# A change to a kernel

A Trainium2 kernel in raw Bass. Each change is traced through the code before it is run; then its result is given, and at the end why.

## The inputs

From the reference program:

~~~python
kernel_name = 'mk_decoder_postln_d2_seqx_r8_2ffb65'
~~~

The reference program's inputs, by name, type and shape:

~~~text
x: float32 [2, 256, 512]
ctx_4096: float32 [2, 512, 512]
mask_1x1xSxS2_ff0: float32 [1, 1, 256, 512]
L0_attn_wq: float32 [4096, 512]
L0_attn_wk: float32 [1024, 512]
L0_attn_wv: float32 [1024, 512]
L0_attn_wo: float32 [512, 4096]
L0_xattn_x1_scale: float32 [1]
L0_xattn_x1_zp: float32 [1]
L0_xattn_x2_scale: float32 [1]
L0_xattn_x2_zp: float32 [1]
L0_ffn_W_res: float32 [16, 512]
L0_ffn_W_pre: float32 [4, 512]
L0_ffn_W_post: float32 [4, 512]
L0_ffn_H_res_base: float32 [4, 4]
L0_ffn_H_pre_base: float32 [4]
L0_ffn_H_post_base: float32 [4]
L0_ffn_gate: float32 [1]
L0_ffn_W_branch: float32 [128, 128]
L1_attn_Wq: float32 [4096, 512]
L1_attn_Wk: float32 [1024, 512]
L1_attn_Wv: float32 [1024, 512]
L1_attn_Wo: float32 [512, 4096]
L1_attn_Wg: float32 [4096, 512]
L1_attn_Win: float32 [32, 512]
L1_attn_dt_bias: float32 [32]
L1_attn_A_log_bias: float32 [32]
L1_attn_gnorm_w: float32 [128]
L1_xattn_Wq: float32 [4096, 512]
L1_xattn_Wk: float32 [1024, 512]
L1_xattn_Wv: float32 [1024, 512]
L1_xattn_Wo: float32 [512, 4096]
L1_xattn_q_norm_w: float32 [128]
L1_xattn_k_norm_w: float32 [128]
L1_ffn_weight: float32 [512, 512]
L1_ffn_bias: float32 [512]
L1_ffn_lora_A: float32 [3, 16, 512]
L1_ffn_lora_B: float32 [3, 512, 16]
L1_ffn_lora_start_indices: int32 [4]
~~~

## The kernel

This version passes the check below. Parts that the changes do not touch are left out, as marked.

~~~python
from contextlib import ExitStack
import math
import concourse.bass as bass
from concourse import mybir
F32 = mybir.dt.float32
F32R = mybir.dt.float32r
BF16 = mybir.dt.bfloat16
I32 = mybir.dt.int32
ALU = mybir.AluOpType
ACT = mybir.ActivationFunctionType
AX = mybir.AxisListType
P = 128
B, L, D = 2, 256, 512
T = B * L
NT = T // P
KC = D // P
C = 512
CT = C // P
HD = 128
NG, GH = 8, 4
STEPS = GH * B
# ... lines 22 to 25 left out
SINK_BLOCK = 10
TAU = 0.1
STREAMS = 4
LORA, RANK = 3, 16
ROUND = 12582912.0
def decoder_kernel(nc, a, out):
    sems = {}
    with ExitStack() as ctx:
# ... lines 34 to 39 left out
        def sem(name):
            if name not in sems:
                sems[name] = ctx.enter_context(nc.semaphore(name))
            return sems[name]
        def due(value):
            return not isinstance(value, int) or value > 0
        x = sb("x", [P, NT, D])
        xT = sb("xT", [P, KC, T])
        wq = [sb(f"wq{i}", [P, KC, GH * HD]) for i in range(2)]
        wkv = [sb(f"wkv{i}", [P, KC, 2 * HD]) for i in range(2)]
        wo = [sb(f"wo{i}", [P, GH, D]) for i in range(2)]
        wg = [sb(f"wg{i}", [P, KC, GH * HD]) for i in range(2)]
        qT = [sb(f"qT{i}", [P, GH, T]) for i in range(2)]
        kT = [sb(f"kT{i}", [P, B * C]) for i in range(2)]
# ... lines 54 to 56 left out
        logit = [sb(f"logit{i}", [P, 2, C]) for i in range(2)]
        prob = [sb(f"prob{i}", [P, 2, C]) for i in range(2)]
        probT = [sb(f"probT{i}", [P, CT, L]) for i in range(2)]
        ident = sb("ident", [P, P])
# ... lines 61 to 65 left out
        rmax = [sb(f"rmax{i}", [P, 8]) for i in range(2)]
        rsum = [sb(f"rsum{i}", [P, 8]) for i in range(2)]
# ... lines 68 to 71 left out
        bank = [ctx.enter_context(nc.psum_tensor(f"bank{i}", [P, 512], F32)) for i in range(8)]
        q2 = sb("q2", [P, B * CT, D])
        quant = sb("quant", [P, 6])
        wmix = sb("wmix", [P, KC, 24])
        base = sb("base", [P, 24])
        gate = sb("gate", [P, 4])
# ... lines 78 to 101 left out
        low = sb("low", [64, T])
# ... lines 103 to 107 left out
        def groups(engine, body, count=NG):
# ... lines 109 to 121 left out
        def rope_psum_copies(eng, l, g, j, src):
            eng.wait_ge(sem(f"{l}_proj"), 5 * g + j + 1)
            if due(5 * g + j - 1):
                eng.wait_ge(sem(f"{l}_rope"), 5 * g + j - 1)
            eng.activation(tmp[j % 2][:, :], src[:, :], ACT.Copy)
            eng.activation(tmp[2 + j % 2][0:64, :], src[64:128, :], ACT.Copy)
            eng.activation(tmp[2 + j % 2][64:128, :], src[0:64, :], ACT.Copy).then_inc(sem(f"{l}_unproj"), 1)
        def rope_sin_part(eng, l, g, j):
            eng.wait_ge(sem(f"{l}_unproj"), 5 * g + j + 1)
            if due(5 * g + j - 1):
                eng.wait_ge(sem(f"{l}_rope"), 5 * g + j - 1)
            eng.tensor_tensor(halves(tmp[4 + j % 2]), halves(tmp[2 + j % 2]), per_batch(sin),
                              ALU.mult).then_inc(sem(f"{l}_sinp"), 1)
        def rope_sum(eng, l, g, j, dst):
            eng.wait_ge(sem(f"{l}_unproj"), 5 * g + j + 1)
            eng.tensor_tensor(halves(tmp[j % 2]), halves(tmp[j % 2]), per_batch(cos),
                              ALU.mult).then_inc(sem(f"{l}_cosp"), 1)
            eng.wait_ge(sem(f"{l}_cosp"), 5 * g + j + 1)
            eng.wait_ge(sem(f"{l}_sinp"), 5 * g + j + 1)
            eng.tensor_tensor(dst, tmp[j % 2][:, :], tmp[4 + j % 2][:, :],
                              ALU.add).then_inc(sem(f"{l}_rope"), 1)
        def halves(t):
            return t[:, :].rearrange("p (b l) -> p b l", b=B)
        def per_batch(t):
            return t[:, :].unsqueeze(1).broadcast_to([P, B, L])
# ... lines 147 to 151 left out
        def split(pool, high, low, t, ready):
            one = ones[:, 0:1].broadcast_to([P, t.shape[2]])
            for c in range(t.shape[1]):
                last = pool.tensor_tensor(high[:, c, :], t[:, c, :], one, ALU.mult)
            last.then_inc(sem("split"), 1)
            pool.wait_ge(sem("split"), ready - 1)
            for c in range(t.shape[1]):
                last = pool.tensor_tensor(low[:, c, :], t[:, c, :], high[:, c, :].bitcast(F32), ALU.subtract)
            last.then_inc(sem("split"), 1)
        def project_split(eng, dst, w, cols, rhs, done):
            for c in range(KC):
                last = product(eng, dst, (w[0][:, c, cols], w[1][:, c, cols]), (rhs[0][c][:, :], rhs[1][c][:, :]),
                               c == 0, c == KC - 1)
            last.then_inc(sem(done), 1)
        def out_split(eng, l, dst, t, heads, w):
            cols = slice(t * P, (t + 1) * P)
            for h in heads:
                last = product(eng, dst[:, :], (att_high[:, h, cols], att_low[:, h, cols]),
                               (w[0][:, h, :], w[1][:, h, :]), h == 0, h == GH - 1)
            if heads[-1] == GH - 1:
                last.then_inc(sem(f"{l}_out"), 1)
        def residual_add(eng, l, g, t, src):
            eng.wait_ge(sem(f"{l}_out"), 4 * g + t + 1)
            if due(4 * (g - 1) + t + 1):
                eng.wait_ge(sem(f"{l}_added"), 4 * (g - 1) + t + 1)
            eng.tensor_tensor(x[:, t, :], x[:, t, :], src[:, :], ALU.add).then_inc(sem(f"{l}_added"), 1)
        OUT_BANKS = [3, 4, 1, 0]
        def l0_load_group(sp, g, p):
# ... lines 180 to 185 stand in the diff
        att_low = over("att_low", [P, GH, T], "attT1")
        wq_high = [over(f"wq_high{i}", [P, KC, GH * HD], f"wg{i}") for i in range(2)]
        wq_low = [over(f"wq_low{i}", [P, KC, GH * HD], f"wq{i}") for i in range(2)]
        wo_low = [over(f"wo_low{i}", [P, GH, D], f"wo{i}") for i in range(2)]
        l0_wo_high = over("l0_wo_high", [P, GH, D], "wg1")
        l0_wk = [over(f"l0_wk{i}", [P, KC, HD], f"kT{i}", T * 4) for i in range(2)]
        l0_xT = ([over(f"l0_xT_high{c}", [P, T], host, at) for c, (host, at) in
                  enumerate((("sig0", 0), ("sig1", 0), ("amask", 0), ("amask", C * 4)))],
# ... lines 194 to 236 stand in the diff
                    pe.matmul(dst[:, 0:P], q0, k0, start=True, stop=False)
                    pe.matmul(dst[:, 0:P], identb[:, :], causal[:, :], start=False, stop=True)
                    pe.matmul(dst[:, P:3 * P], q1, kT[p][:, b * L:(b + 1) * L], start=True, stop=False,
                              skip_group_check=True)
# ... lines 241 to 313 stand in the diff
            def value(n, p):
# ... lines 315 to 421 stand in the diff
                        dve.wait_ge(sem("l0_exp"), 8 * g + s - 1)
# ... lines 423 to 489 stand in the diff
                   .then_inc(sem("low_part"), 1)
            for c in range(KC):
                dve.wait_ge(sem("high_part"), KC + c + 1)
                dve.tensor_tensor(wq_low[0][:, c, :], wq[0][:, c, :], wq_high[0][:, c, :].bitcast(F32),
# ... lines 494 to 505 stand in the diff
            for t in range(NT + 1):
                if t < NT:
                    add(t)
                if t:
                    dve.wait_ge(sem(done), before + t)
                    dve.bn_stats(stat[:, t - 1, :], x[:, t - 1, :]).then_inc(sem("ln_stat"), 1)
        def ln_vector(dve, n):
            for t in range(NT):
                dve.wait_ge(sem("ln_stat"), 2 * NT * n + t + 1)
                dve.bn_aggr(mv[:, t, :], stat[:, t, :]).then_inc(sem("ln_stat"), 1)
            dve.wait_ge(sem("ln_stat"), 2 * NT * (n + 1))
            dve.tensor_scalar(lnr[:, 0, :], mv[:, :, 1], LN_EPS, None, ALU.add).then_inc(sem("ln_var"), 1)
            dve.wait_ge(sem("ln_rstd"), n + 1)
            for t in range(NT):
                dve.tensor_scalar(x[:, t, :], x[:, t, :], mv[:, t, 0:1], lnr[:, 1, t:t + 1],
                                  ALU.subtract, ALU.mult).then_inc(sem("ln_x"), 1)
# ... lines 522 to 525 left out
        def ln_tensor(pe, n):
            for t in range(NT):
                pe.wait_ge(sem("ln_x"), NT * n + t + 1)
                for c in range(KC):
                    last = pe.transpose(bank[TURN_BANKS[t]][:, c * P:(c + 1) * P], x[:, t, c * P:(c + 1) * P],
                                        ident[:, :])
                last.then_inc(sem("ln_turn"), 1)
        def ln_split(dve, n):
            for t in range(NT):
                dve.wait_ge(sem("ln_xT"), NT * n + t + 1)
                cols = slice(t * P, (t + 1) * P)
                dve.tensor_tensor(xT_low[:, :, cols],
                                  bank[TURN_BANKS[t]][:, :].rearrange("p (c t) -> p c t", c=KC),
                                  xT_high[:, :, cols].bitcast(F32), ALU.subtract).then_inc(sem("low_part"), 1)
        def ln_scalar(act, n, high=None):
            for t in range(NT):
                act.wait_ge(sem("ln_turn"), NT * n + t + 1)
                dst = xT[:, :, t * P:(t + 1) * P] if high is None else high[:, :, t * P:(t + 1) * P]
                act.activation(dst,
                               bank[TURN_BANKS[t]][:, :].rearrange("p (c t) -> p c t", c=KC), ACT.Copy)\
                   .then_inc(sem("ln_xT"), 1)
        def fake_quant(eng, t, k, done, seen=0):
            s, z, r = quant[:, 2 * k:2 * k + 1], quant[:, 2 * k + 1:2 * k + 2], quant[:, 4 + k:5 + k]
            src, dst = t if isinstance(t, tuple) else (t, t)
            for n, (a0, a1, o0, o1) in enumerate(((r, z, ALU.mult, ALU.add), (0.0, 255.0, ALU.max, ALU.min),
                                                  (ROUND, ROUND, ALU.add, ALU.subtract),
                                                  (z, s, ALU.subtract, ALU.mult))):
                if n:
                    if due(seen + n):
                        eng.wait_ge(sem(done), seen + n)
                eng.tensor_scalar(dst, src if n == 0 else dst, a0, a1, o0, o1).then_inc(sem(done), 1)
# ... lines 557 to 567 left out
        def cross_tensor(pe):
            q1 = attT[0]
            pe.wait_ge(sem("quant_c"), 4 * B * CT)
# ... lines 571 to 599 left out
        def step(dve, ins):
            tally[0] += 1
            ins.then_inc(sem("vector_step"), 1)
            dve.wait_ge(sem("vector_step"), tally[0])
# ... lines 604 to 609 left out
        def mix_vector(dve):
# ... lines 611 to 628 left out
            dve.tensor_tensor(e, pp, mb, ALU.subtract).then_inc(sem("soft_in"), 1)
            z4, t4, h4 = rows4(zlog[:, :, :]), rows4(ztmp[:, :, :]), rows4(hres[:, :, :])
            step(dve, dve.tensor_scalar(zlog[:, :, :], mix[:, :, 0:16], 1.0 / TAU, None, ALU.mult))
            for side in range(2):
                src = z4 if side == 0 else h4
# ... lines 634 to 637 left out
                dve.tensor_tensor(t4, src, wide(mx), ALU.subtract).then_inc(sem("sink_in"), 1)
                dve.wait_ge(sem("sink_exp"), side + 1)
                t_lines = t4 if side == 0 else rows4(ztmp[:, :, :], True)
                dve.tensor_reduce(vec4(zsm[:, 2, :]), t_lines, AX.X, ALU.add).then_inc(sem("sink_sum"), 1)
# ... lines 642 to 657 left out
            first = SINK_BLOCK - 1
# ... lines 659 to 679 left out
            done = [0] * NT
            def stats(t):
                dve.wait_ge(sem("mixed"), done[t])
                dve.bn_stats(stat[:, t, :], x[:, t, :]).then_inc(sem("ln_stat"), 1)
            for t in range(NT):
# ... lines 685 to 687 left out
                at = [0] * STREAMS
                for j in range(STREAMS):
# ... lines 690 to 696 left out
                    for i in range(STREAMS):
                        acci = acc[:, i * P:(i + 1) * P]
                        h = hres[:, t, i * 4 + j:i * 4 + j + 1]
                        if due(at[i]):
                            dve.wait_ge(sem("mixed"), at[i])
# ... lines 702 to 712 left out
        def sink_rounds(eng, who, r0, n, h4=None, over_rows=None, over_cols=None):
            for k in range(n):
                for side in range(2):
# ... lines 716 to 731 left out
                    eng.tensor_reduce(vec4(zsm[:, 2 + side, :]), lines, AX.X, ALU.add).then_inc(sem("norm4"), 1)
# ... lines 733 to 735 left out
                    eng.reciprocal(factor, zsm[:, 2 + side, :]).then_inc(sem("norm4"), 1)
                    eng.wait_ge(sem("norm4"), 3 * half_step + 2)
                    eng.tensor_tensor(h4, h4, wide(factor), ALU.mult).then_inc(sem("norm4"), 1)
        def sink_scalar(act):
# ... lines 740 to 742 left out
            act.activation(gate[:, 1:2], gate[:, 1:2], ACT.Exp).then_inc(sem("soft_exp"), 1)
# ... lines 744 to 787 left out
        def low_weights(eng, done, high, low, t):
            for c in range(KC):
                last = eng.tensor_tensor(low[:, c, :], t[:, c, :], high[:, c, :].bitcast(F32), ALU.subtract)
            last.then_inc(sem(done), 1)
# ... lines 792 to 810 left out
        def dt_turn(pe):
            pe.wait_ge(sem("dt_vector"), 4)
            for n in range(10):
                src, at = ((row(6), n * P), (row(5), (n - 4) * P), (row(7), (n - 8) * L))[(n >= 4) + (n >= 8)]
                last = pe.transpose(bank[5][:, n * 32:(n + 1) * 32], src[:, at:at + P], ident[0:32, 0:32])
            last.then_inc(sem("dt_turn"), 1)
        def dt_scalar(act):
# ... lines 818 to 820 left out
            for c in range(KC):
                act.activation(xT_high[:, c, :], xT[:, c, :], ACT.Copy).then_inc(sem("high_part"), 1)
# ... lines 823 to 827 left out
            for b in range(B):
                last = act.activation(row(7)[:, b * L:b * L + P], row(6)[:, b * L:b * L + P], ACT.Exp, scale=-1.0,
                                      bias=row(6)[:, b * L + P - 1:b * L + P])
# ... lines 831 to 834 left out
        def dt_vector(dve):
            dve.wait_ge(sem("dt_scalar"), 1)
            step(dve, dve.tensor_scalar(hvec[:, 3:4], hvec[:, 2:3], -1.0, None, ALU.mult))
            for c in range(KC):
                dve.wait_ge(sem("high_part"), L1_HIGH + 2 + c + 1)
                dve.tensor_tensor(l1_xT[1][c], xT[:, c, :], l1_xT[0][c].bitcast(F32), ALU.subtract)\
                   .then_inc(sem("low_part"), 1)
# ... lines 842 to 864 left out
        def l1_load_keys(sp, g, p):
            if due(g - 1):
                sp.wait_ge(sem("l1_kvdone"), g - 1)
            sp.dma_start(wkv[p][:, :, :], weights_of("l1_wkv", g)).then_inc(sem(f"l1_wkv{p}"), 16)
        def l1_load_queries(sp, g):
            if due(5 * g):
                sp.wait_ge(sem("l1_proj"), 5 * g)
            sp.dma_start(wq[0][:, :, :], weights_of("l1_wq", g)).then_inc(sem("l1_wq0"), 16)
# ... lines 873 to 876 left out
        def l1_load_outputs(sp, g):
            if due(4 * g):
                sp.wait_ge(sem("l1_out"), 4 * g)
            sp.dma_start(wo[0][:, :, :], weights_of("l1_wo", g)).then_inc(sem("l1_wo0"), 16)
# ... lines 881 to 886 left out
        def l1_load_rows(sp, g, p):
            for b in range(B):
                if due(2 * (g - 1)):
                    sp.wait_ge(sem("l1_dexp"), 2 * (g - 1))
                src = a["g_rows"][bass.ds(GH * g, GH), b * L:(b + 1) * L]
                sp.dma_start(grow(b, p), src.unsqueeze(0).broadcast_to([P, GH, L])).then_inc(sem(f"l1_rows{b}{p}"), 16)
        def l1_tensor(pe):
            def body(g, p):
# ... lines 895 to 911 left out
                def scores(b):
                    for n, (kt, qt) in enumerate(((0, 0), (0, 1), (1, 1))):
                        if due(6 * g + 3 * (b - 1) + n + 1):
                            pe.wait_ge(sem("l1_w"), 6 * g + 3 * (b - 1) + n + 1)
                        pe.matmul(bank[3 + n][:, :], kT[p][:, b * L + kt * P:b * L + (kt + 1) * P],
                                  qT[p][:, :, b * L + qt * P:b * L + (qt + 1) * P], start=True, stop=True)\
                          .then_inc(sem("l1_score"), 1)
# ... lines 919 to 935 left out
                    pe.wait_ge(sem("att_low"), L1_ATT + 4 * g + n)
# ... lines 937 to 941 left out
                    pe.wait_ge(sem("att_low"), L1_ATT + 4 * g + t + 1)
                    out_split(pe, "l1", bank[L1_OUT[t]], t, [0, 1, 2, 3], (l1_wo_high, wo_low[0]))
                pe.wait_ge(sem("split"), L0_SPLIT + 4 * g + 2)
# ... lines 945 to 948 left out
                pe.wait_ge(sem("att_low"), L1_ATT + 4 * g)
# ... lines 950 to 954 left out
                pe.wait_ge(sem("split"), L0_SPLIT + 4 * g + 3)
# ... lines 956 to 961 left out
                pe.wait_ge(sem("split"), L0_SPLIT + 4 * g + 4)
# ... lines 963 to 975 left out
                pe.wait_ge(sem("low_part"), L1_LOW + KC + g + 1)
# ... lines 977 to 985 left out
            pe.wait_ge(sem("low_part"), L1_LOW + KC)
            groups(nc.tensor, body)
        def l1_scalar(act):
            def body(g, p, last_group):
# ... lines 990 to 997 left out
                def sigmoid(t):
# ... lines 999 to 1002 left out
                    at = 3 * (4 * g + t)
# ... lines 1004 to 1016 left out
                def headed(n):
                    act.wait_ge(sem("l1_zturn"), 4 * g + n + 1)
                    if due(4 * g):
                        act.wait_ge(sem("l1_out"), 4 * g)
                    act.activation(att_high[:, :, n * P:(n + 1) * P],
                                   bank[2][:, :].rearrange("p (h t) -> p h t", h=GH), ACT.Copy,
                                   scale=dvec[:, 0:1]).then_inc(sem("l1_headed"), 1)
# ... lines 1024 to 1091 left out
        def l1_vector(dve):
            def body(g, p, last_group):
# ... lines 1094 to 1133 left out
                def rest(n):
                    dve.wait_ge(sem("l1_headed"), 4 * g + n + 1)
                    at = (slice(None), slice(None), slice(n * P, (n + 1) * P))
                    dve.scalar_tensor_tensor(att_low[at], bank[2][:, :].rearrange("p (h t) -> p h t", h=GH),
                                             dvec[:, 0:1], att_high[at].bitcast(F32), ALU.mult, ALU.subtract)\
                       .then_inc(sem("att_low"), 1)
# ... lines 1140 to 1179 left out
        KV_BANKS = [2, 7]
# ... lines 1181 to 1218 left out
        def kv_copy(act, unit):
# ... lines 1220 to 1224 left out
            src = bank[KV_BANKS[n % 2]][:, :].rearrange("p (t c) -> p t c", t=2)
# ... lines 1226 to 1259 left out
        def x_tensor(pe):
            def query(n, p, h):
                if h == 0:
                    pe.wait_ge(sem("split"), x_wq_ready(n))
# ... lines 1264 to 1287 left out
            def body(g, p, last_group):
# ... lines 1289 to 1292 left out
                def scores(s):
# ... lines 1294 to 1319 left out
                        pe.wait_ge(sem("att_low"), X_LOW + 8 * g + s - 1)
# ... lines 1321 to 1349 left out
                pe.wait_ge(sem("split"), x_wo_ready(g, last_group))
                pe.wait_ge(sem("x_scaled"), 16 * g + 16)
                pe.wait_ge(sem("att_low"), X_LOW + 8 * g + 6)
# ... lines 1353 to 1355 left out
                pe.wait_ge(sem("att_low"), X_LOW + 8 * g + 8)
# ... lines 1357 to 1401 left out
                def exps(s):
                    act.wait_ge(sem("x_max"), 8 * g + s + 1)
                    if due(16 * g + 2 * (s - 1)):
                        act.wait_ge(sem("x_turn"), 16 * g + 2 * (s - 1))
                    for c in range(2):
                        last = act.activation(prob[s % 2][:, c, :], logit[s % 2][:, c, :], ACT.Exp,
                                              bias=rmax[s % 2][:, c:c + 1], accum_out=rsum[s % 2][:, c:c + 1])
                    last.then_inc(sem("x_exp"), 1)
                def turned(s):
                    if due(8 * g + s - 1):
                        act.wait_ge(sem("x_value"), 8 * g + s - 1)
                    for half_ in range(2):
                        act.wait_ge(sem("x_turn"), 16 * g + 2 * s + half_ + 1)
                        act.activation(probT[s % 2][:, 2 * half_:2 * half_ + 2, :].rearrange("p a b -> p (a b)"),
                                       bank[5 + half_][:, :], ACT.Copy).then_inc(sem("x_turned"), 1)
                def headed(s):
                    h, b = s // B, s % B
                    if s == 0:
                        if due(4 * g):
                            act.wait_ge(sem("x_out"), 4 * g)
                    act.wait_ge(sem("x_value"), 8 * g + s + 1)
                    act.activation(att_high[:, h, b * L:(b + 1) * L], bank[VALUE_BANKS[s % 2]][:, 0:L],
                                   ACT.Copy).then_inc(sem("x_headed"), 1)
# ... lines 1425 to 1521 left out
                def normalise(s):
                    dve.wait_ge(sem("x_exp"), 8 * g + s + 1)
                    dve.reciprocal(rsum[s % 2][:, 2:4], rsum[s % 2][:, 0:2]).then_inc(sem("x_recip"), 1)
                    dve.wait_ge(sem("x_recip"), 8 * g + s + 1)
                    for c in range(2):
                        last = dve.tensor_scalar(prob[s % 2][:, c, :], prob[s % 2][:, c, :],
                                                 rsum[s % 2][:, 2 + c:3 + c], None, ALU.mult)
                    last.then_inc(sem("x_norm"), 1)
# ... lines 1530 to 1534 left out
                                      ALU.subtract).then_inc(sem("att_low"), 1)
# ... lines 1536 to 1583 left out
                pe.wait_ge(sem("low"), 2)
# ... lines 1585 to 1599 left out
                                  sel[:, b:b + 1], None, ALU.mult).then_inc(sem("low"), 1)
# ... lines 1601 to 1609 left out
            sp.dma_start(xT[:, :, :], a["xT"]).then_inc(sem("ld_xT"), 16)
# ... lines 1611 to 1617 left out
                sp.dma_start(dst, a[name].broadcast_to([P, dst.shape[1]])).then_inc(sem("ld_small"), 16)
            for dst, name in ((wmix[:, :, :], "wmix"), (branch[:, :], "branch"), (eye4[:, :], "eye4")):
                sp.dma_start(dst, a[name]).then_inc(sem("ld_small"), 16)
# ... lines 1621 to 1627 left out
            sp.wait_ge(sem("l0_score"), 8 * NG)
            sp.wait_ge(sem("l0_out"), 4 * NG)
# ... lines 1630 to 1720 left out
            pe.wait_ge(sem("low_part"), L1_LOW + KC + NG + NT)
# ... lines 1722 to 1742 left out
def kernel(**inputs):
# ... lines 1744 to 1761 left out
    key = np.where(rows < 35, 0.5, np.where(rows < 107, 1.5, 1.0)).astype(f32)
    first = np.where(rows[:P, None] >= 107, key[None, :P], f32(1.0))
# ... lines 1764 to 1811 left out
    aps["g_rows"] = nc.dram_tensor("g_rows", (NG * GH, T), mb.dt.float32, kind="Internal").ap()
# ... lines 1813 to 1818 left out
~~~

## The check

Each version is built for the chip and then run in the instruction-level simulator with its race detector on. The run must end, and the outputs must be finite and agree with the reference within bounds. A version can fail by a data race, a semaphore race, a deadlock, NaN or inf, wrong values, a read of memory that it has not written, or a refusal by the build. The simulator fills memory that was never written with NaN and refuses most reads of bytes that still belong to an earlier tile.

## Change 1, to the kernel above

~~~diff
--- before.py
+++ after.py
@@ -180,6 +180,8 @@
             for name, dst, used, per in (("wkv", wkv, "kvdone", 1), ("wq", wq, "proj", 5), ("wo", wo, "out", 4)):
                 if due(per * (g - 1)):
                     sp.wait_ge(sem(f"l0_{used}"), per * (g - 1))
+                if name == "wkv" and due(5 * g - 9):
+                    sp.wait_ge(sem("l0_proj"), 5 * g - 9)
                 sp.dma_start(dst[p][:, :, :], a[f"l0_{name}"][bass.ds(g, 1)].rearrange("a p c n -> (a p) c n"))\
                   .then_inc(sem(f"l0_{name}{p}"), 16)
         att_high = over("att_high", [P, GH, T], "attT0")
@@ -194,43 +196,51 @@
                  [over(f"l0_xT_low{c}", [P, T], host, C * 4)
                   for c, host in enumerate(("logit0", "logit1", "prob0", "prob1"))])
         def l0_wk_ready(n):
-            return 2 if isinstance(n, int) and n == 0 else 6 * n - 2
-        def l0_wo_ready(g, last):
-            return 46 if last else 6 * g + 8
-        L0_SPLIT = 46
+            return 2 * n + 2
+        def l0_wq_chunk(n, c):
+            return 2 * KC * (n - 1) + c + 1
+        def l0_wo_chunk(g, c, last):
+            return KC * (2 * g + (0 if last else 1)) + c + 1
+        L0_SPLIT = 2 * NG
+        L0_LATE = [3, 4]
+        def l0_step(p, s):
+            return (p, s // GH, s % GH) if s >= 0 else (1 - p, 1, STEPS + s - GH)
         def l0_tensor(pe):
-            def loads(n, p):
-                return 8 * (n - p) + 16
-            def key(n, p):
+            def key(n, freed):
                 pe.wait_ge(sem("split"), l0_wk_ready(n))
-                if due(5 * n):
-                    pe.wait_ge(sem("l0_unproj"), 5 * n)
-                project_split(pe, bank[0][:, :], l0_wk, slice(0, HD), l0_xT, "l0_proj")
-            def value(n, p):
-                pe.wait_ge(sem(f"l0_wkv{p}"), loads(n, p))
-                if due(8 * (n - 1)):
-                    pe.wait_ge(sem("l0_headed"), 8 * (n - 1))
-                for t in range(NT):
+                if freed:
+                    pe.wait_ge(sem(freed[0]), freed[1])
+                project_split(pe, bank[1][:, :], l0_wk, slice(0, HD), l0_xT, "l0_proj")
+            def value(n, p, tiles):
+                if tiles[0] == 0:
+                    pe.wait_ge(sem(f"l0_wkv{p}"), 8 * (n - p) + 16)
+                    if due(5 * n - 1):
+                        pe.wait_ge(sem("l0_unproj"), 5 * n - 1)
+                for t in tiles:
                     for c in range(KC):
-                        last = pe.matmul(bank[2][:, t * P:(t + 1) * P], xT[:, c, t * P:(t + 1) * P],
+                        last = pe.matmul(bank[6][:, t * P:(t + 1) * P], xT[:, c, t * P:(t + 1) * P],
                                          wkv[p][:, c, HD:2 * HD], start=(c == 0), stop=(c == KC - 1))
-                last.then_inc(sem("l0_kvdone"), 1)
-            def query(n, p, h):
-                if isinstance(n, int) and n == 0:
-                    pe.wait_ge(sem("low_part"), 2 * KC)
-                else:
-                    pe.wait_ge(sem("split"), 6 * n)
-                if due(5 * n + h):
-                    pe.wait_ge(sem("l0_unproj"), 5 * n + h)
-                project_split(pe, bank[(h + 1) % 2][:, :], (wq_high[0], wq_low[p]),
-                              slice(h * HD, (h + 1) * HD), l0_xT, "l0_proj")
+                if tiles[-1] == NT - 1:
+                    last.then_inc(sem("l0_kvdone"), 1)
+            def query(n, p, h, dst, freed):
+                if h == 0:
+                    if isinstance(n, int) and n == 0:
+                        pe.wait_ge(sem("low_part"), 2 * KC)
+                    else:
+                        pe.wait_ge(sem("l0_split"), l0_wq_chunk(n, KC - 1))
+                if freed:
+                    pe.wait_ge(sem(freed[0]), freed[1])
+                project_split(pe, dst[:, :], (wq_high[0], wq_low[p]), slice(h * HD, (h + 1) * HD), l0_xT, "l0_proj")
             def body(g, p, last):
+                n = g + 1
+                first = isinstance(g, int) and g == 0
                 def scores(s):
-                    h, b = s // B, s % B
+                    b, h = s // GH, s % GH
                     dst = bank[3 + s % 2]
                     if due(8 * g + s - 1):
                         pe.wait_ge(sem("l0_scaled"), 8 * g + s - 1)
-                    pe.wait_ge(sem("l0_rope"), 5 * g + 2 + h)
+                    if b == 0:
+                        pe.wait_ge(sem("l0_rope"), 5 * g + 2 + h)
                     k0 = kT[p][:, b * L:b * L + P]
                     q0 = qT[p][:, h, b * L:b * L + P]
                     q1 = qT[p][:, h, b * L + P:(b + 1) * L]
@@ -241,73 +251,82 @@
                     pe.matmul(dst[:, 2 * P:3 * P], identb[:, :], causal[:, :], start=False, stop=True,
                               skip_group_check=True).then_inc(sem("l0_score"), 1)
                 def turn_probs(s):
-                    dst = bank[5 + s % 2]
                     pe.wait_ge(sem("l0_norm"), 8 * g + s + 1)
-                    if due(8 * g + s - 1):
-                        pe.wait_ge(sem("l0_turned"), 8 * g + s - 1)
+                    if due(8 * g + s):
+                        pe.wait_ge(sem("l0_turned"), 8 * g + s)
                     src = prob[s % 2][:, 0, :]
                     for at in (0, P, 2 * P):
-                        done = pe.transpose(dst[:, at:at + P], src[:, at:at + P], ident[:, :])
+                        done = pe.transpose(bank[5][:, at:at + P], src[:, at:at + P], ident[:, :])
                     done.then_inc(sem("l0_turn"), 1)
                 def values(s):
-                    h, b = s // B, s % B
+                    at, b, h = l0_step(p, s)
                     dst = bank[7 if s % 2 == 0 else 2]
                     pe.wait_ge(sem("l0_turned"), 8 * g + s + 1)
-                    pe.wait_ge(sem("l0_v"), g + 1 if last else g + 2)
+                    if s == 0:
+                        pe.wait_ge(sem("l0_v"), g + 1)
                     if due(8 * g + s - 1):
                         pe.wait_ge(sem("att_low"), 8 * g + s - 1)
                     pt = probT[s % 2][:, :, :].rearrange("p a b -> p (a b)")
-                    pe.matmul(dst[:, 0:L], v[p][:, 2 * b, :], pt[:, 0:L], start=True, stop=False,
+                    pe.matmul(dst[:, 0:L], v[at][:, 2 * b, :], pt[:, 0:L], start=True, stop=False,
                               skip_group_check=True)
-                    pe.matmul(dst[:, P:L], v[p][:, 2 * b + 1, :], pt[:, L:L + P], start=False, stop=True,
+                    pe.matmul(dst[:, P:L], v[at][:, 2 * b + 1, :], pt[:, L:L + P], start=False, stop=True,
                               skip_group_check=True).then_inc(sem("l0_value"), 1)
-                def pair(step, h):
-                    step(B * h)
-                    step(B * h + 1)
-                n = None if last else g + 1
-                if due(4 * g):
-                    pe.wait_ge(sem("l0_added"), 4 * g)
-                pair(scores, 0)
-                if not last:
-                    key(n, 1 - p)
-                pair(turn_probs, 0)
-                pair(scores, 1)
-                if not last:
-                    value(n, 1 - p)
-                pair(values, 0)
-                pair(turn_probs, 1)
-                pair(scores, 2)
-                if not last:
-                    query(n, 1 - p, 0)
-                pair(values, 1)
-                if not last:
-                    query(n, 1 - p, 1)
-                pair(turn_probs, 2)
-                pair(scores, 3)
-                if not last:
-                    query(n, 1 - p, 2)
-                pair(values, 2)
-                if not last:
-                    query(n, 1 - p, 3)
-                pair(turn_probs, 3)
-                w = (l0_wo_high, wo_low[p])
-                pe.wait_ge(sem("split"), l0_wo_ready(g, last))
-                pe.wait_ge(sem("l0_scaled"), 8 * g + 8)
-                pe.wait_ge(sem("att_low"), 8 * g + 6)
-                out_split(pe, "l0", bank[3], 0, [0, 1, 2], w)
-                pair(values, 3)
-                out_split(pe, "l0", bank[4], 1, [0, 1, 2], w)
-                pe.wait_ge(sem("att_low"), 8 * g + 8)
-                out_split(pe, "l0", bank[3], 0, [3], w)
-                out_split(pe, "l0", bank[4], 1, [3], w)
-                pe.wait_ge(sem("l0_unproj"), 5 * (g + 2) if not last else 5 * NG)
-                out_split(pe, "l0", bank[1], 2, [0, 1, 2, 3], w)
-                out_split(pe, "l0", bank[0], 3, [0, 1, 2, 3], w)
+                def out_early(t):
+                    pe.wait_ge(sem("l0_split"), l0_wo_chunk(g, KC - 1, last))
+                    pe.wait_ge(sem("att_low"), 8 * g + 4)
+                    if last:
+                        pe.wait_ge(sem("l0_added"), 4 * g - t)
+                    else:
+                        pe.wait_ge(sem("l0_unproj"), 5 * n + t + 2)
+                    out_split(pe, "l0", bank[t], t, [0, 1, 2, 3], (l0_wo_high, wo_low[p]))
+                def out_late(t):
+                    pe.wait_ge(sem("att_low"), 8 * g)
+                    if t == 2:
+                        pe.wait_ge(sem("l0_added"), 4 * g - 2)
+                    else:
+                        pe.wait_ge(sem("l0_unproj"), 5 * g + 5)
+                    out_split(pe, "l0", bank[3 - t], t, [0, 1, 2, 3], (l0_wo_high, wo_low[1 - p]))
+                for s in range(STEPS):
+                    scores(s)
+                    if s or not first:
+                        turn_probs(s - 1)
+                    if s == 0:
+                        query(g, p, 3, bank[0], ("l0_unproj", 2) if first else ("l0_added", 4 * g - 3))
+                    if s in (1, 2) and not first:
+                        out_late(s + 1)
+                    if not last:
+                        if s == 3:
+                            key(n, ("l0_unproj", 3) if first else ("l0_added", 4 * g - 1))
+                        if s == 4:
+                            query(n, 1 - p, 0, bank[0], ("l0_unproj", 5) if first else ("l0_added", 4 * g))
+                        if s == 5:
+                            query(n, 1 - p, 1, bank[1], ("l0_unproj", 5 * n + 1))
+                        if 2 <= s <= 5:
+                            value(n, 1 - p, (s - 2,))
+                    if s >= 6:
+                        out_early(s - 6)
+                    if s or not first:
+                        values(s - 1)
+                    if s == 7 and not last:
+                        query(n, 1 - p, 2, bank[6], ("l0_v", n + 1))
+                if last:
+                    w = (l0_wo_high, wo_low[p])
+                    turn_probs(7)
+                    pe.wait_ge(sem("l0_scaled"), 8 * g + 8)
+                    pe.wait_ge(sem("att_low"), 8 * g + 7)
+                    out_split(pe, "l0", bank[L0_LATE[0]], 2, [0, 1, 2], w)
+                    values(7)
+                    out_split(pe, "l0", bank[L0_LATE[1]], 3, [0, 1, 2], w)
+                    pe.wait_ge(sem("att_low"), 8 * g + 8)
+                    out_split(pe, "l0", bank[L0_LATE[0]], 2, [3], w)
+                    out_split(pe, "l0", bank[L0_LATE[1]], 3, [3], w)
+            pe.wait_ge(sem("ld_xT"), 2 * 16)
+            value(0, 0, (0, 1, 2, 3))
             pe.wait_ge(sem("low_part"), KC)
-            key(0, 0)
-            value(0, 0)
-            for h in range(GH):
-                query(0, 0, h)
+            key(0, None)
+            query(0, 0, 0, bank[0], None)
+            query(0, 0, 1, bank[1], ("l0_unproj", 1))
+            query(0, 0, 2, bank[6], ("l0_v", 1))
             pe.wait_ge(sem("ld_const"), 6 * 16)
             piped_groups(nc.tensor, body)
         def l0_scalar(act):
@@ -315,107 +334,118 @@
                 act.wait_ge(sem("l0_kvdone"), n + 1)
                 if due(8 * (n - 1)):
                     act.wait_ge(sem("l0_value"), 8 * (n - 1))
-                act.activation(v[p][:, 0:NT, :].rearrange("p a b -> p (a b)"), bank[2][:, :], ACT.Copy)\
+                act.activation(v[p][:, 0:NT, :].rearrange("p a b -> p (a b)"), bank[6][:, :], ACT.Copy)\
                    .then_inc(sem("l0_v"), 1)
             def body(g, p, last):
+                n = g + 1
+                first = isinstance(g, int) and g == 0
                 def exps(s):
                     act.wait_ge(sem("l0_max"), 8 * g + s + 1)
                     if due(8 * g + s - 1):
                         act.wait_ge(sem("l0_turn"), 8 * g + s - 1)
-                    for n, (at, to) in enumerate(((0, P), (P, 3 * P))):
+                    for m, (at, to) in enumerate(((0, P), (P, 3 * P))):
                         done = act.activation(prob[s % 2][:, 0, at:to], logit[s % 2][:, 0, at:to], ACT.Exp,
-                                              bias=rmax[s % 2][:, n:n + 1],
-                                              accum_out=rsum[s % 2][:, n:n + 1])
+                                              bias=rmax[s % 2][:, m:m + 1],
+                                              accum_out=rsum[s % 2][:, m:m + 1])
                     done.then_inc(sem("l0_exp"), 1)
                 def turned(s):
                     act.wait_ge(sem("l0_turn"), 8 * g + s + 1)
                     if due(8 * g + s - 1):
                         act.wait_ge(sem("l0_value"), 8 * g + s - 1)
                     act.activation(probT[s % 2][:, :, :].rearrange("p a b -> p (a b)")[:, 0:3 * P],
-                                   bank[5 + s % 2][:, 0:3 * P], ACT.Copy).then_inc(sem("l0_turned"), 1)
+                                   bank[5][:, 0:3 * P], ACT.Copy).then_inc(sem("l0_turned"), 1)
                 def headed(s):
-                    h, b = s // B, s % B
+                    at, b, h = l0_step(p, s)
+                    if s >= 0 and h == 0:
+                        if due(4 * g - 2 + 2 * b):
+                            act.wait_ge(sem("l0_out"), 4 * g - 2 + 2 * b)
                     act.wait_ge(sem("l0_value"), 8 * g + s + 1)
                     act.activation(att_high[:, h, b * L:(b + 1) * L], bank[7 if s % 2 == 0 else 2][:, 0:L],
                                    ACT.Copy).then_inc(sem("l0_headed"), 1)
-                def pair(step, h):
-                    step(B * h)
-                    step(B * h + 1)
-                n = None if last else g + 1
-                pair(exps, 0)
-                if not last:
-                    rope_psum_copies(act, "l0", n, 0, bank[0])
-                pair(turned, 0)
-                pair(exps, 1)
-                if not last:
-                    value(n, 1 - p)
-                if due(4 * g):
-                    act.wait_ge(sem("l0_out"), 4 * g)
-                pair(headed, 0)
-                pair(turned, 1)
-                pair(exps, 2)
-                if not last:
-                    rope_psum_copies(act, "l0", n, 1, bank[1])
-                pair(headed, 1)
-                if not last:
-                    rope_psum_copies(act, "l0", n, 2, bank[0])
-                pair(turned, 2)
-                pair(exps, 3)
-                if not last:
-                    rope_psum_copies(act, "l0", n, 3, bank[1])
-                pair(headed, 2)
-                if not last:
-                    rope_psum_copies(act, "l0", n, 4, bank[0])
-                pair(turned, 3)
-                pair(headed, 3)
+                def query_weights(chunks):
+                    act.wait_ge(sem(f"l0_wq{1 - p}"), 8 * (n - (1 - p)) + 16)
+                    act.wait_ge(sem("l0_proj"), 5 * g + 5)
+                    for c in chunks:
+                        act.activation(wq_high[0][:, c, :], wq[1 - p][:, c, :], ACT.Copy).then_inc(sem("l0_high"), 1)
+                def out_weights(chunks):
+                    act.wait_ge(sem(f"l0_wo{p}"), 8 * (g - p) + 16)
+                    if due(4 * g):
+                        act.wait_ge(sem("l0_out"), 4 * g)
+                    for c in chunks:
+                        act.activation(l0_wo_high[:, c, :], wo[p][:, c, :], ACT.Copy).then_inc(sem("l0_high"), 1)
+                for s in range(STEPS):
+                    if s or not first:
+                        turned(s - 1)
+                    exps(s)
+                    if s in (1, 2) and not last:
+                        query_weights((2 * s - 2, 2 * s - 1))
+                    if s in (3, 4):
+                        out_weights((2 * s - 6, 2 * s - 5))
+                    if s == 0:
+                        rope_psum_copies(act, "l0", g, 4, bank[0])
+                    if 3 <= s <= 5 and not last:
+                        rope_psum_copies(act, "l0", n, s - 3, bank[(1, 0, 1)[s - 3]])
+                    if s == 6 and not last:
+                        value(n, 1 - p)
+                    if s or not first:
+                        headed(s - 1)
+                    if s == 7 and not last:
+                        rope_psum_copies(act, "l0", n, 3, bank[6])
+                if last:
+                    turned(7)
+                    headed(7)
             act.wait_ge(sem("ld_xT"), 2 * 16)
             for c in range(KC):
                 act.activation(l0_xT[0][c][:, :], xT[:, c, :], ACT.Copy).then_inc(sem("high_part"), 1)
+            value(0, 0)
             act.wait_ge(sem("l0_wq0"), 16)
             for c in range(KC):
                 act.activation(wq_high[0][:, c, :], wq[0][:, c, :], ACT.Copy).then_inc(sem("high_part"), 1)
-            rope_psum_copies(act, "l0", 0, 0, bank[0])
-            value(0, 0)
-            for h in range(GH):
-                rope_psum_copies(act, "l0", 0, h + 1, bank[(h + 1) % 2])
+            for j, k in enumerate((1, 0, 1, 6)):
+                rope_psum_copies(act, "l0", 0, j, bank[k])
             piped_groups(nc.scalar, body)
         def l0_gpsimd(pool):
-            def split_keys(n, p, ready):
+            def split_keys(n, p):
                 if due(8 * (n - p) + 16):
                     pool.wait_ge(sem(f"l0_wkv{p}"), 8 * (n - p) + 16)
                 if due(5 * (n - 1) + 1):
                     pool.wait_ge(sem("l0_proj"), 5 * (n - 1) + 1)
-                split(pool, l0_wk[0], l0_wk[1], wkv[p][:, :, 0:HD], ready)
+                split(pool, l0_wk[0], l0_wk[1], wkv[p][:, :, 0:HD], l0_wk_ready(n))
             def body(g, p, last):
                 n = g + 1
+                def low_chunks(chunks, at, high, low, t):
+                    for c in chunks:
+                        pool.wait_ge(sem("l0_high"), at(c))
+                        pool.tensor_tensor(low[:, c, :], t[:, c, :], high[:, c, :].bitcast(F32), ALU.subtract)\
+                            .then_inc(sem("l0_split"), 1)
+                def out_weights(chunks):
+                    low_chunks(chunks, lambda c: l0_wo_chunk(g, c, last), l0_wo_high, wo_low[p], wo[p])
+                rope_sin_part(pool, "l0", g, 4)
                 if not last:
-                    if due(8 * (n - (1 - p)) + 16):
-                        pool.wait_ge(sem(f"l0_wq{1 - p}"), 8 * (n - (1 - p)) + 16)
-                    if due(5 * n):
-                        pool.wait_ge(sem("l0_proj"), 5 * n)
-                    split(pool, wq_high[0], wq_low[1 - p], wq[1 - p], 6 * n)
+                    low_chunks((0, 1, 2, 3), lambda c: l0_wq_chunk(n, c), wq_high[0], wq_low[1 - p], wq[1 - p])
+                out_weights((0, 1))
+                if not last:
                     rope_sin_part(pool, "l0", n, 0)
-                pool.wait_ge(sem(f"l0_wo{p}"), 8 * (g - p) + 16)
-                if due(4 * g):
-                    pool.wait_ge(sem("l0_out"), 4 * g)
-                split(pool, l0_wo_high, wo_low[p], wo[p], l0_wo_ready(g, last))
+                out_weights((2, 3))
                 if not last:
                     rope_sin_part(pool, "l0", n, 1)
+                    rope_sin_part(pool, "l0", n, 2)
                 if not isinstance(g, int) or g < NG - 2:
-                    split_keys(g + 2, p, l0_wk_ready(g + 2))
+                    split_keys(g + 2, p)
                 if not last:
-                    for j in range(2, 5):
-                        rope_sin_part(pool, "l0", n, j)
+                    rope_sin_part(pool, "l0", n, 3)
             pool.wait_ge(sem("ld_xT"), 2 * 16)
-            split_keys(0, 0, l0_wk_ready(0))
+            split_keys(0, 0)
             pool.wait_ge(sem("ld_const"), 6 * 16)
             rope_sin_part(pool, "l0", 0, 0)
-            split_keys(1, 1, l0_wk_ready(1))
-            for j in range(1, 5):
+            split_keys(1, 1)
+            for j in range(1, 4):
                 rope_sin_part(pool, "l0", 0, j)
             piped_groups(nc.gpsimd, body)
         def l0_vector(dve):
             def body(g, p, last):
+                n = g + 1
+                first = isinstance(g, int) and g == 0
                 def maxima(s):
                     dve.wait_ge(sem("l0_score"), 8 * g + s + 1)
                     if due(8 * g + s - 1):
@@ -423,67 +453,64 @@
                     dve.tensor_tensor(logit[s % 2][:, 0, 0:3 * P], bank[3 + s % 2][:, 0:3 * P], keys[:, :],
                                       ALU.mult).then_inc(sem("l0_scaled"), 1)
                     dve.wait_ge(sem("l0_scaled"), 8 * g + s + 1)
-                    for n, (at, to) in enumerate(((0, P), (P, 3 * P))):
-                        done = dve.tensor_reduce(rmax[s % 2][:, n:n + 1], logit[s % 2][:, 0, at:to], AX.X,
+                    for m, (at, to) in enumerate(((0, P), (P, 3 * P))):
+                        done = dve.tensor_reduce(rmax[s % 2][:, m:m + 1], logit[s % 2][:, 0, at:to], AX.X,
                                                  ALU.max, negate=True)
                     done.then_inc(sem("l0_max"), 1)
                 def normalise(s):
                     dve.wait_ge(sem("l0_exp"), 8 * g + s + 1)
                     dve.reciprocal(rsum[s % 2][:, 2:4], rsum[s % 2][:, 0:2]).then_inc(sem("l0_recip"), 1)
                     dve.wait_ge(sem("l0_recip"), 8 * g + s + 1)
-                    for n, (at, to) in enumerate(((0, P), (P, 3 * P))):
+                    for m, (at, to) in enumerate(((0, P), (P, 3 * P))):
                         done = dve.tensor_scalar(prob[s % 2][:, 0, at:to], prob[s % 2][:, 0, at:to],
-                                                 rsum[s % 2][:, 2 + n:3 + n], None, ALU.mult)
+                                                 rsum[s % 2][:, 2 + m:3 + m], None, ALU.mult)
                     done.then_inc(sem("l0_norm"), 1)
                 def rest(s):
-                    h, b = s // B, s % B
+                    at, b, h = l0_step(p, s)
                     dve.wait_ge(sem("l0_headed"), 8 * g + s + 1)
                     at = (slice(None), h, slice(b * L, (b + 1) * L))
                     dve.tensor_tensor(att_low[at], bank[7 if s % 2 == 0 else 2][:, 0:L],
                                       att_high[at].bitcast(F32), ALU.subtract).then_inc(sem("att_low"), 1)
-                def pair(step, h):
-                    step(B * h)
-                    step(B * h + 1)
                 def quantise(k):
                     if isinstance(g, int) and g in (1, NG - 2):
                         t = k + (0 if g == 1 else CT)
-                        dve.wait_ge(sem("ld_ctx"), 16)
+                        if t == 0:
+                            dve.wait_ge(sem("ld_small"), 6 * 16)
+                            dve.reciprocal(quant[:, 4:6], quant[:, 0:4:2])
+                            dve.tensor_scalar(gate[:, 1:2], gate[:, 0:1], -1.0, 80.0, ALU.mult, ALU.min)\
+                               .then_inc(sem("quant"), 1)
+                            dve.wait_ge(sem("quant"), 1)
+                            dve.wait_ge(sem("ld_ctx"), 16)
                         fake_quant(dve, q2[:, t, :], 1, "quant_c", 4 * t)
-                n = None if last else g + 1
-                pair(maxima, 0)
-                pair(normalise, 0)
-                pair(maxima, 1)
-                quantise(0)
-                if not last:
-                    if due(8 * (n - 1)):
-                        dve.wait_ge(sem("l0_score"), 8 * (n - 1))
-                    rope_sum(dve, "l0", n, 0, kT[1 - p][:, 0:T])
-                pair(normalise, 1)
-                pair(rest, 0)
-                pair(maxima, 2)
-                pair(rest, 1)
-                pair(normalise, 2)
-                quantise(1)
-                if not last:
-                    rope_sum(dve, "l0", n, 1, qT[1 - p][:, 0, :])
-                pair(maxima, 3)
-                if not last:
-                    rope_sum(dve, "l0", n, 2, qT[1 - p][:, 1, :])
-                pair(rest, 2)
-                pair(normalise, 3)
-                if not last:
-                    rope_sum(dve, "l0", n, 3, qT[1 - p][:, 2, :])
-                quantise(2)
-                pair(rest, 3)
-                if not last:
-                    rope_sum(dve, "l0", n, 4, qT[1 - p][:, 3, :])
-                quantise(3)
+                for s in range(STEPS):
+                    maxima(s)
+                    if s >= 2 or not first:
+                        rest(s - 2)
+                    if s == 0 and not first:
+                        residual_add(dve, "l0", g - 1, 1, bank[1])
+                    if s in (2, 3) and not first:
+                        residual_add(dve, "l0", g - 1, s, bank[3 - s])
+                    if s == 7 and not last:
+                        if first:
+                            dve.wait_ge(sem("ld_x"), 16)
+                        residual_add(dve, "l0", g, 0, bank[0])
+                    normalise(s)
+                    if s < 2:
+                        rope_sum(dve, "l0", g, s + 3, qT[p][:, s + 2, :])
+                    if 4 <= s <= 6 and not last:
+                        if s == 4:
+                            if due(8 * g):
+                                dve.wait_ge(sem("l0_score"), 8 * g)
+                            rope_sum(dve, "l0", n, 0, kT[1 - p][:, 0:T])
+                        else:
+                            rope_sum(dve, "l0", n, s - 4, qT[1 - p][:, s - 5, :])
+                    if s in (2, 3, 6, 7):
+                        quantise((2, 3, 6, 7).index(s))
                 if last:
-                    sums_and_stats(dve, 0, lambda t: residual_add(dve, "l0", g, t, bank[OUT_BANKS[t]]),
-                                   "l0_added", 4 * g)
-                else:
-                    for t in range(NT):
-                        residual_add(dve, "l0", g, t, bank[OUT_BANKS[t]])
+                    rest(6)
+                    rest(7)
+                    homes = [bank[0], bank[1], bank[L0_LATE[0]], bank[L0_LATE[1]]]
+                    sums_and_stats(dve, 0, lambda t: residual_add(dve, "l0", g, t, homes[t]), "l0_added", 4 * g)
             for c in range(KC):
                 dve.wait_ge(sem("high_part"), c + 1)
                 dve.tensor_tensor(l0_xT[1][c][:, :], xT[:, c, :], l0_xT[0][c][:, :].bitcast(F32), ALU.subtract)\
@@ -494,12 +521,8 @@
                                   ALU.subtract).then_inc(sem("low_part"), 1)
             dve.wait_ge(sem("ld_const"), 6 * 16)
             rope_sum(dve, "l0", 0, 0, kT[0][:, 0:T])
-            for h in range(GH):
+            for h in range(2):
                 rope_sum(dve, "l0", 0, h + 1, qT[0][:, h, :])
-            dve.wait_ge(sem("ld_x"), 16)
-            dve.wait_ge(sem("ld_small"), 6 * 16)
-            dve.reciprocal(quant[:, 4:6], quant[:, 0:4:2])
-            dve.tensor_scalar(gate[:, 1:2], gate[:, 0:1], -1.0, 80.0, ALU.mult, ALU.min).then_inc(sem("quant"), 1)
             piped_groups(nc.vector, body)
         TURN_BANKS = [5, 6, 7, 2]
         def sums_and_stats(dve, n, add, done, before):
~~~

### Trace

1. Inventory.
- `l0_load_group`: the wkv load gains a wait on `l0_proj`.
- Helpers: `l0_wk_ready` is `2n+2`, `L0_SPLIT` is 16, and two chunk counters and `l0_step` are new.
- `l0_tensor`: eight single steps, keys in bank 1, queries in banks 0, 1, 6, 0, values in 6, transposes in 5. Output tiles 2 and 3 are deferred to the next group.
- `l0_scalar`: takes over the high halves with the new `l0_high`.
- `l0_gpsimd`: writes low halves with the new `l0_split`.
- `l0_vector`: single steps, moved residual adds, moved quant setup.
- Prologues and last-group tails are reordered.

2. Weight reloads. Does wkv(g) overwrite keys still being split? For g=2 the new wait is `5*2-9` = 1, which is key(0) finished, and key(0) waited for its split. `l0_kvdone` at g-1 covers value(g-2). For wq, `5*(g-1)` covers query 3 of g-2. For wo, `4*(g-1)` covers all four outputs of g-2, the late ones included. SP issues in order, so wkv(g+2) sits behind wo(g+1), which waits out 4g. That is met at PE step 2 of group g, which does not need the keys of g+2. No cycle.

3. `split` counts. n=0 gives 1, 2; n=1 gives 3, 4; n=7 gives 15, 16. With NG=8, `L0_SPLIT` = 16 agrees. `split_keys(g+2,p)` runs for g up to 5, thus n up to 7. It waits for `l0_proj` 5(g+1)+1, key(g+1), before rewriting `l0_wk`.

4. `l0_high` and `l0_split`. Group g, not last: query chunks get 8g+1..8g+4 and output chunks 8g+5..8g+8. The last group (g=7) has output chunks only, 57..60; `KC*(2*7+0)+c+1` gives 57..60. ScalarE emits query chunks at s=1, 2 and output chunks at 3, 4; the pool consumes them in that order. `wq_high` is overwritten after `l0_proj` 5g+5, which is query 3 at PE step 0. `l0_wo_high` is overwritten after `l0_out` 4g, after both late outputs of g-1. The low halves lie over their sources, but each in-place write follows the ScalarE read through `l0_high`.

5. Banks 0 and 1, middle group g=3, n=4. `l0_added` becomes 9 at step 7 of group 2, 10 at s=0, 11 at s=2 (bank 1), 12 at s=3 (bank 0).
- query 3 into bank 0 waits 9: output tile 0 has been read.
- `out_late(2)` into bank 1 waits 10: tile 1 read.
- `out_late(3)` into bank 0 waits `l0_unproj` 20: query 3 copied.
- key(4) into bank 1 waits 11; query(4,0) into bank 0 waits 12.
- query(4,1) into bank 1 waits `l0_unproj` 21.
- `out_early(0)` waits 22, `out_early(1)` waits 23.
Every reader of the bank is covered. In group 0 the substitutes are `l0_unproj` 2, 3 and 5, the copies of q0, q1 and q3. The last group's early outputs wait added 28 and 27, which are tiles 3 and 2.

6. Bank 6. value(n) waits `l0_unproj` 5n-1, which is q2 of g copied; q2 of n waits `l0_v` n+1. Value tiles are four complete accumulation groups in turn, so a later start does not destroy an open sum: it clears bits, not data, as the Trainium skill's PSUM page states. ScalarE writes `v[1-p]` after `l0_value` 8g, which includes the deferred values(-1).

7. Is the single transpose bank 5 safe? turn(s) waits `l0_turned` 8g+s, the copy of s-1. Banks 3 and 4 are released by `l0_scaled`, and 7 and 2 by `att_low`. For s=-1, `-1 % 2` is 1, so bank 2, prob 1 and probT 1 match step 7, and `l0_step` gives b=1, h=3 with `v[1-p]`.

8. Attention columns. headed(0) waits out 4g-2, outputs 0 and 1 of g-1, the readers of batch 0. headed(4) waits out 4g for batch 1. `out_early` waits `att_low` 8g+4, all heads of batch 0; `out_late` waits 8g, all heads of batch 1 of the previous group. The last group's heads 0 to 2 wait 8g+7 and head 3 waits 8g+8.

9. Rope temporaries. Copy (n,0) waits rope 5n-1, yet rope(g,4), count 5n, also uses `tmp[0]`. Is that a race? ScalarE reaches the copy at s=3 after exps(3), which waits `l0_max` 8g+4. VectorE raises it in maxima(3), two steps after rope_sum(g,4), which itself waited `l0_cosp` and `l0_sinp`. VectorE is a strict FIFO with a drain between operations, and the dependent maxima chain stands between, so the temporaries are free. The pool's sine for (n,0) waits the unproj that follows.

10. Query and key destinations. `kT[1-p]` is written after `l0_score` 8g. j=1 and 2 follow it on VectorE; j=3 and 4 are written at s=0, 1 of their own group. scores(2) waits rope 5g+4 and scores(3) 5g+5; both arrive by VectorE steps 0 and 1, before maxima(2) is needed. scores for b=1 need no new head.

11. Cycle search.
- DVE s: maxima(s) needs scores(s), emitted before turn(s-1); rest(s-2) needs headed(s-2), from ScalarE step s-1 and PE step s-1.
- PE s=1: `out_late(2)` needs rest(-1) at DVE s=1, needing headed(-1) at ScalarE s=0.
- PE s=3: the key needs the residual at DVE s=2, fed by PE s=1.
- PE s=4: query 0 needs pool chunks fed by ScalarE s=1, 2. The pool's first item, sine(g,4), needs the ScalarE s=0 copy.
- PE s=6: output weights need ScalarE s=4; the pool's sine(n,0) between needs ScalarE s=3.
- PE s=7: q2 needs ScalarE s=6, fed by values ended at PE s=5. The pool's sine(n,3) is last.
- Tail: turn(7), values(7) after `att_low` 8g+6, headed(7), rest(7) all advance.
All dependencies point to an earlier place.

12. Moved quant setup. It runs in group 1 at t=0, waiting `ld_small` and `ld_ctx`; the wait on `quant` 1 follows reciprocal and gate. fake_quant counts are 4t, with t 0..3 in group 1 and 4..7 in group 6. The `ld_x` wait moved to the first residual add, still ahead of any shown `x` write.

13. Prologue. value(0) on bank 6 has its own waits; key in 1, q0 in 0, q1 in 1 after unproj 1, q2 in 6 after `l0_v` 1. ScalarE copies from `(1, 0, 1, 6)`, matching. VectorE sums j=0..2, then j=3, 4 in group 0. `piped_groups` is left out; the code assumes group 0 arrives as an integer, which the printed lines neither prove nor deny.

14. Weighing. No printed line shows a fault. The riskiest access is the reuse of `tmp[0]` by copy (n,0), closed by `act.wait_ge(sem("l0_max"), 8 * g + s + 1)` at s=3. Next is bank 0 between query 3, the late output and query 0, closed by the added and unproj counts. The forecast is a pass, with residual doubt over unseen lines.

Verdict before the run: it passes the check (chance of passing: 80 in 100).

### Result

The version passed the check. It also gave the right result on a Trainium2 chip.

## Why change 1 passed

A near version failed with a data race:

~~~text
RaceCondition: Single-core race (core 0)
WRITE(wkv0) without proper synchronization with prior op READ(wkv0) which is Pool instruction #11, but this WRITE is only synchronized with Pool instructions through #4. The current op is SDMA packets on HWDGE queue of SP (qSPDynamicHW) engines 0,1,2,3,4,5,6,7,8,9,10,11,12,13,14,15 (#22 on engine 0).
Prior Instruction I-3156 :  PL TensorTensor wait:S[split]>=1 out=[dt.float32r@l0_wk1_59_set:[[512, 128], [1, 128]]] in=[dt.float32@wkv0_set:[[1024, 128], [1, 128]], dt.float32@l0_wk0_58_set:[[512, 128], [1, 128]]] op=AluOpType.subtract 
[cut]
~~~

From that version to this one:

~~~diff
--- before.py
+++ after.py
@@ -181,4 +181,6 @@
                 if due(per * (g - 1)):
                     sp.wait_ge(sem(f"l0_{used}"), per * (g - 1))
+                if name == "wkv" and due(5 * g - 9):
+                    sp.wait_ge(sem("l0_proj"), 5 * g - 9)
                 sp.dma_start(dst[p][:, :, :], a[f"l0_{name}"][bass.ds(g, 1)].rearrange("a p c n -> (a p) c n"))\
                   .then_inc(sem(f"l0_{name}{p}"), 16)
~~~

The weight reload is where the near version broke. The prologue now issues `value(0, 0, (0, 1, 2, 3))` before `key(0, None)`. For g=2 the old wait, `l0_kvdone` >= 1, shows only that value(0) is done. It no longer shows that the Pool engine has finished splitting the keys out of `wkv[0]`. The old prologue ran `key(0, 0)` first. TensorE matmuls complete in program order, as the Trainium skill's TensorE page states, so `l0_kvdone` then implied key(0), which had waited for `split`.

The added `sp.wait_ge(sem("l0_proj"), 5 * g - 9)` restores this. It equals 5(g-2)+1, the count of key(g-2), so for g=2 it is 1, and key(0) itself waits `split` >= 2.

The near version lacks only those two lines. Its message names a WRITE of `wkv0` by an SP queue DMA against a Pool subtract with `wait:S[split]>=1` and output `l0_wk1`. That is the low half of `split_keys(0, 0)`; the write is likely the g=2 load, since the message is cut. For n >= 1 the value tiles end at s=5, after the key at s=3, so `l0_kvdone` already covers the key there. The rule comes from the message and the code: a DMA may overwrite a buffer that another engine's compute reads only after a wait that implies its last reader there has finished.

The trace in hindsight. The forecast was right. Step 2 decided it: for g=2 it evaluated `5*2-9` as 1 and tied that to key(0) and its split. It did not say why the line became necessary, namely value(0) moving ahead of key(0).

Step 9 leans on "a drain between operations", which the skill's VectorE page says is no data-visibility fence. Its conclusion stands on a semaphore chain instead: scores(3) waits `l0_rope` 5g+5, and exps(3) follows through `l0_score` and `l0_max`.

Step 13 rests on the left-out `piped_groups`. The pass settles in the simulator, and one chip run agrees, that group 0 is handled properly and that the cycle search of step 11 missed no deadlock.

To carry over. When work on an in-order engine is reordered, as value(0) before key(0) here, list every wait that used the later item's semaphore to stand for the earlier one, and check that each buffer reload still implies its last reader on every other engine.
